# A change to a kernel

A Trainium2 kernel in raw Bass for eight cores. Each change is traced through the code before it is run; then its result is given, and at the end why.

## The inputs

From the reference program:

~~~python
kernel_name = 'mk_seq_postln_d1_jaxref_r8_890d24'
_drawn_inputs = setup_inputs
def setup_inputs(seed: int=0):
    np.random.seed(seed)
    _w = jnp.asarray
    def _L0_attn_setup():
        import jax, jax.numpy as jnp
        import numpy as np
        B, S, HID = (2, 256, 256)
        NH, D_NOPE, D_ROPE, D_Q, D_V, LORA = (16, 128, 64, 192, 128, 64)
        SCALE = D_Q ** (-0.5)
        EPS = 1e-06
        def _rms_norm(x, weight, eps=EPS):
            xf = x.astype(jnp.float32)
            var = jnp.mean(xf * xf, axis=-1, keepdims=True)
            return (weight * (xf * jax.lax.rsqrt(var + eps))).astype(x.dtype)
        def _rotate_half(x):
            half = x.shape[-1] // 2
            return jnp.concatenate([-x[..., half:], x[..., :half]], axis=-1)
        key = jax.random.key(seed)
        ks = jax.random.split(key, 5)
        return {'hidden_states': jax.random.normal(ks[0], (B, S, HID), dtype=jnp.float32), 'Wq': jax.random.normal(ks[1], (NH * D_Q, HID), dtype=jnp.float32) * 0.02, 'Wkva': jax.random.normal(ks[2], (LORA + D_ROPE, HID), dtype=jnp.float32) * 0.02, 'kv_a_norm_weight': jnp.ones((LORA,), dtype=jnp.float32), 'Wkvb': jax.random.normal(ks[3], (NH * (D_NOPE + D_V), LORA), dtype=jnp.float32) * 0.02, 'Wo': jax.random.normal(ks[4], (HID, NH * D_V), dtype=jnp.float32) * 0.02, 'cos': jnp.ones((1, D_ROPE), dtype=jnp.float32), 'sin': jnp.zeros((1, D_ROPE), dtype=jnp.float32)}
    _L0_attn_in = _L0_attn_setup()
    def _L0_ffn_setup():
        import jax, jax.numpy as jnp
        import numpy as np
        DIM_IN = 256
        DIM_HIDDEN = 1024
        key = jax.random.key(seed)
        k_x, k_g, k_u, k_d = jax.random.split(key, 4)
        s_in = 1.0 / np.sqrt(DIM_IN)
        s_hid = 1.0 / np.sqrt(DIM_HIDDEN)
        x = jax.random.normal(k_x, (4, 256, DIM_IN), dtype=jnp.float32)
        w_gate = jax.random.uniform(k_g, (DIM_HIDDEN, DIM_IN), jnp.float32, -s_in, s_in)
        w_up = jax.random.uniform(k_u, (DIM_HIDDEN, DIM_IN), jnp.float32, -s_in, s_in)
        w_down = jax.random.uniform(k_d, (DIM_IN, DIM_HIDDEN), jnp.float32, -s_hid, s_hid)
        return {'x': x, 'w_gate': w_gate, 'w_up': w_up, 'w_down': w_down}
    _L0_ffn_in = _L0_ffn_setup()
    _d = {'L0_attn_hidden_states': _L0_attn_in['hidden_states'], 'L0_attn_Wq': _L0_attn_in['Wq'], 'L0_attn_Wkva': _L0_attn_in['Wkva'], 'L0_attn_kv_a_norm_weight': _L0_attn_in['kv_a_norm_weight'], 'L0_attn_Wkvb': _L0_attn_in['Wkvb'], 'L0_attn_Wo': _L0_attn_in['Wo'], 'L0_attn_cos': _L0_attn_in['cos'], 'L0_attn_sin': _L0_attn_in['sin'], 'L0_ffn_w_gate': _L0_ffn_in['w_gate'], 'L0_ffn_w_up': _L0_ffn_in['w_up'], 'L0_ffn_w_down': _L0_ffn_in['w_down']}
    _x0 = _d['L0_attn_hidden_states']
    _d['L0_attn_hidden_states'] = jax.random.normal(jax.random.fold_in(jax.random.key(seed), 1), (8, 256, 256), dtype=_x0.dtype)
    del _x0
    return _d
def setup_inputs(seed=0):
    import zlib
    import numpy as np
    out = dict(_drawn_inputs(seed))
    spreads = {'L0_attn_kv_a_norm_weight': (1.0, 0.6),
     'L0_attn_cos': (1.0, 0.6),
     'L0_attn_sin': (0.0, 0.8)}
    factors = {'L0_attn_Wq': 8.0}
    for name, (base, spread) in spreads.items():
        noise = np.random.default_rng([zlib.crc32(name.encode()), seed]).standard_normal(out[name].shape)
        drawn = base * np.exp(spread * noise) if base else spread * noise
        out[name] = jnp.asarray(drawn.astype(out[name].dtype))
    for name, factor in factors.items():
        out[name] = (out[name] * factor).astype(out[name].dtype)
    return out
~~~

## The kernel

This version passes the check below. Parts that the changes do not touch are left out, as marked.

~~~python
from contextlib import ExitStack
import numpy as np
import concourse.bass as bass
from concourse import mybir
from concourse.alu_op_type import AluOpType as ALU
F32 = mybir.dt.float32
F32R = mybir.dt.float32r
ACT = mybir.ActivationFunctionType
N_CORES = 8
P = 128
S, HID = 256, 256
NH, NOPE, ROPE, DV, LORA = 16, 128, 64, 128, 64
DQ = NOPE + ROPE
FF = 1024
NT = S // P
NC = HID // P
NP = NH // 2
NJ = FF // P
NL = 4
ND = 2
WF = 2 * 2 * NC * P
A_SLOTS, B_SLOTS, F_SLOTS = 4, 3, 3
PROJECTED = {NP - 2: [0], NP - 1: [1, 2, 3]}
SPLIT_IN = [[], [0], [1], [2], [3], [4], [], []]
FIRST_POOL = 5
TURNED = 4
BY_TOKENS = 4
SCALE = float(DQ) ** -0.5
RMS_EPS = 1e-6
LN_EPS = 1e-5
MASKED = -3.0e38
TOP = 3.4e38
CAUSAL = 3 * P
WA_K, WA_PE, WA = 2 * HID, 2 * HID + 2 * LORA, 2 * HID + 2 * LORA + NC * 2 * ROPE
HALF = ROPE // 2
AT_SIN, AT_NORM, LINE = ROPE, 2 * ROPE, 2 * ROPE + LORA
ROW_SAME, ROW_SWAP, ROW = LORA, LORA + ROPE, LORA + 2 * ROPE
XW = NC * (S + P)
WB_O, WB = 2 * LORA, 2 * LORA + 2 * HID
def layer(nc, xw_in, x_in, line_in, wa, wb, wff, out):
    with ExitStack() as ctx:
        def sb(name, shape, dt=F32):
            return ctx.enter_context(nc.sbuf_tensor(name, shape, dt))
        def pb(name, shape):
            return ctx.enter_context(nc.psum_tensor(name, shape, F32))
        def sem(name):
            return ctx.enter_context(nc.semaphore(name))
        warm = sb("warm", [P, S], F32R)
        ident = sb("ident", [P, P])
# ... lines 50 to 62 left out
        b_hi, b_lo = (sb(f"b_{n}", [P, NP, HID], F32R) for n in ("hi", "lo"))
# ... lines 64 to 67 left out
        xt_hi, xt_lo = (sb(f"xt_{n}", [P, NC, S], F32R) for n in ("hi", "lo"))
        ckv = sb("ckv", [P, NT, P])
        squares = sb("squares", [P, NT, LORA])
        ssq, msq, rms = (sb(n, [P, NT]) for n in ("ssq", "msq", "rms"))
        kt = sb("kt", [P, P])
        kt_hi, kt_lo = (sb(f"kt_{n}", [P, S], F32R) for n in ("hi", "lo"))
        at = sb("at", [P, HID])
        q0 = sb("q0", [P, 2, 2, P])
        q1_hi, q1_lo = (sb(f"q1_{n}", [P, 2, 2, P], F32R) for n in ("hi", "lo"))
        prob = sb("prob", [P, 2, 2, CAUSAL])
        nmax, rowsum, rrow = (sb(n, [P, 2, 2, NT]) for n in ("nmax", "rowsum", "rrow"))
        pt = sb("pt", [P, 2, CAUSAL])
        o_hi, o_lo = (sb(f"o_{n}", [P, NP, S], F32R) for n in ("hi", "lo"))
        x_tok = sb("x_tok", [P, NT, HID])
        stats = sb("stats", [P, NT, 6])
        moments = sb("moments", [P, NT, 2])
        vareps, rstd = sb("vareps", [P, NT]), sb("rstd", [P, NT])
        x1, y = sb("x1", [P, NT, HID]), sb("y", [P, NT, HID])
# ... lines 86 to 91 left out
        s_ps = [pb(f"s_ps{h}", [P, 512]) for h in range(2)]
        t_ps = [pb(f"t_ps{h}", [P, 512]) for h in range(2)]
        o_ps = pb("o_ps", [P, 2, S])
        o_bank = o_ps[:, :, :].rearrange("p h s -> p (h s)")
        early_q_ps = o_ps
        a_ps = pb("a_ps", [P, 512])
        b_ps = pb("b_ps", [P, 512])
# ... lines 99 to 120 left out
        b_done, b_hi_ready, b_lo_ready = sem("b_done"), sem("b_hi_ready"), sem("b_lo_ready")
        at_done, at_ready = sem("at_done"), sem("at_ready")
        q_done, q_act_ready, q_lo_ready = sem("q_done"), sem("q_act_ready"), sem("q_lo_ready")
        s_done, max_ready, exp_ready, rrow_ready, prob_ready, t_done, pt_ready = (
            [sem(f"{n}{h}") for h in range(2)] for n in (
                "s_done", "max_ready", "exp_ready", "rrow_ready", "prob_ready", "t_done", "pt_ready"))
        o_done, o_hi_ready, o_lo_ready = (sem(n) for n in ("o_done", "o_hi_ready", "o_lo_ready"))
# ... lines 128 to 139 left out
        def a_fold(to, s):
            return to[:, :, 2 * s:2 * s + 2, 0:LORA]
        def a_rope(to, s):
            return to[:, :, 2 * s:2 * s + 2, LORA:P]
        def q_bank(s):
            return early_q_ps if s == 1 else q_ps
        def o_of_ps(s):
            return (s_ps[0] if s == NP - 2 else o_bank)[:, 0:S]
        def fold_bank(s):
            return s_ps[0] if s == 1 else a_ps
        def fold_of_ps(s):
            return fold_bank(s)[:, 0:NC * P].rearrange("p (c h l) -> p c h l", c=NC, h=2)
        def rope_of_raw(s):
            return wa_raw[:, s % A_SLOTS, WA_PE:WA].rearrange("p (c h d) -> p c h d", c=NC, h=2)
        def gu_of(parts, g, c, j):
            at = ((j % 2 * 2 + g) * NC + c) * P
            return parts[:, j // 2, at:at + P]
        def four_of(parts, g, c):
            return parts[:, 0:BY_TOKENS // 2, :].rearrange("p i (j g c f) -> p g c i j f", j=2, g=2, c=NC)[:, g, c, :, :, :]
        def unit(j):
            return j - BY_TOKENS + NT
        def chunk_of(parts, n):
            return parts[:, n // 2, n % 2 * (WF // 2):(n % 2 + 1) * (WF // 2)]
        def raw_of(n):
            return ff_raw[:, n // 2 % F_SLOTS, n % 2 * (WF // 2):(n % 2 + 1) * (WF // 2)]
        def dn_of(parts, j):
            return parts[:, NL + j // 4, j % 4 * HID:(j % 4 + 1) * HID]
        block = ctx.enter_context(nc.Block())
        @block.sync
        def _(sp):
            def load_a(s):
                if s >= A_SLOTS:
                    sp.wait_ge(a_done, s - A_SLOTS + 1)
                    sp.wait_ge(pe_lo_ready, s - A_SLOTS + 1)
                sp.dma_start(wa_raw[:, s % A_SLOTS, :], wa[s]).then_inc(wa_loaded[s], 16)
            def load_b(s):
                if s >= B_SLOTS:
                    sp.wait_ge(b_done, s - B_SLOTS + 1)
                sp.dma_start(wb_raw[:, s % B_SLOTS, :], wb[s]).then_inc(wb_loaded[s], 16)
            def load_f(i):
                if i >= F_SLOTS:
                    sp.wait_ge(gu_lo_ready, min(2 * (i - F_SLOTS + 1), FIRST_POOL))
                if i == F_SLOTS + 2:
                    sp.wait_ge(late_lo_ready, 1)
                sp.dma_start(ff_raw[:, i % F_SLOTS, :], wff[i]).then_inc(ff_loaded[i], 16)
            load_a(0)
            sp.dma_start(xw[:, :], xw_in).then_inc(xw_loaded, 16)
            for s in range(1, A_SLOTS):
                load_a(s)
            load_b(0)
            load_b(1)
            load_a(4)
            load_f(0)
            load_a(5)
            load_b(2)
            load_a(6)
            load_f(1)
            load_b(3)
            load_a(7)
            load_b(4)
            load_f(2)
# ... lines 201 to 212 left out
        def _(pe):
            def three(ps, w_hi, w_lo, m_hi, m_lo, start, stop):
                nc.tensor.matmul(ps, w_hi, m_hi, start=start, stop=False)
                nc.tensor.matmul(ps, w_hi, m_lo, start=False, stop=False)
                return nc.tensor.matmul(ps, w_lo, m_hi, start=False, stop=stop)
            def keep_busy(n, ps):
                for _ in range(n):
                    nc.tensor.matmul(ps[:, 0:S], warm[:, 0:P], warm[:, :], start=True, stop=True)
            def fold_a(s):
                pe.wait_ge(wa_loaded[s], 16)
                if s >= 2:
                    pe.wait_ge(a_lo_ready, 1 if s == 2 else s)
                for c in range(NC):
                    for h in range(2):
                        at = (c * 2 + h) * LORA
                        last = nc.tensor.matmul(fold_bank(s)[:, at:at + LORA],
                                                wa_raw[:, s % A_SLOTS, h * HID + c * P:h * HID + (c + 1) * P],
                                                wa_raw[:, s % A_SLOTS, WA_K + h * LORA:WA_K + (h + 1) * LORA],
                                                start=True, stop=True)
                last.then_inc(a_done, 1)
            def fold_turned(s):
                pe.wait_ge(wa_loaded[s], 16)
                for h in range(2):
                    last = nc.tensor.matmul(b_ps[h * LORA:(h + 1) * LORA, HID:2 * HID],
                                            wa_raw[:, s % A_SLOTS, WA_K + h * LORA:WA_K + (h + 1) * LORA],
                                            wa_raw[:, s % A_SLOTS, h * HID:(h + 1) * HID], start=True, stop=True)
                last.then_inc(at_done, 1)
            def turn_fold(s):
                pe.wait_ge(at_ready, s - TURNED + 1)
                pe.wait_ge(a_lo_ready, s)
                for c in range(NC):
                    last = nc.tensor.transpose(a_ps[:, c * P:(c + 1) * P], at[:, c * P:(c + 1) * P], ident[:, :])
                last.then_inc(a_done, 1)
            def queries(s):
                if s >= 2:
                    pe.wait_ge(q_lo_ready, 1 if s == 2 else s)
                pe.wait_ge(a_lo_ready, s + 1)
                pe.wait_ge(pe_lo_ready, s + 1)
                for h in range(2):
                    n = 2 * s + h
                    for c in range(NC):
                        if n == 0:
                            pe.wait_ge(xt_lo_ready[c], 1)
                        last = three(q_bank(s)[:, h, :], a_hi[:, c, n, :], a_lo[:, c, n, :], xt_hi[:, c, :], xt_lo[:, c, :],
                                     c == 0, c == NC - 1)
                last.then_inc(q_done, 1)
            def scores(s):
                pe.wait_ge(q_lo_ready, s + 1)
                i = s % 2
                for h in range(2):
                    if s >= 1:
                        pe.wait_ge(max_ready[h], s)
                    nc.tensor.matmul(s_ps[h][:, 0:P], q0[:, i, h, :], kt[:, :], start=True, stop=True)
                    last = three(s_ps[h][:, P:CAUSAL], q1_hi[:, i, h, :], q1_lo[:, i, h, :], kt_hi[:, :], kt_lo[:, :],
                                 True, True)
                    last.then_inc(s_done[h], 1)
            def transposes(s):
                for h in range(2):
                    if s >= 1:
                        pe.wait_ge(pt_ready[h], s)
                    pe.wait_ge(prob_ready[h], s + 1)
                    for i in range(3):
                        last = nc.tensor.transpose(t_ps[h][:, i * P:(i + 1) * P],
                                                   prob[:, s % 2, h, i * P:(i + 1) * P], ident[:, :])
                    last.then_inc(t_done[h], 1)
            def values(s):
                for h in range(2):
                    pe.wait_ge(pt_ready[h], s + 1)
                if s == NP - 2:
                    pe.wait_ge(max_ready[0], NP)
                elif s >= 1:
                    pe.wait_ge(o_lo_ready, min(s, NP - 2))
                for k in range(NT):
                    cols = slice(0, S) if k == 0 else slice(S, CAUSAL)
                    for h in range(2):
                        last = nc.tensor.matmul(o_of_ps(s)[h * LORA:(h + 1) * LORA, k * P:S], ckv[:, k, 0:LORA],
                                                pt[:, h, cols], start=(k == 0), stop=(k == NT - 1))
                last.then_inc(o_done, 1)
            def fold_b(s):
                pe.wait_ge(wb_loaded[s], 16)
                if s >= 1:
                    pe.wait_ge(b_lo_ready, s)
                for h in range(2):
                    last = nc.tensor.matmul(b_ps[h * LORA:(h + 1) * LORA, 0:HID],
                                            wb_raw[:, s % B_SLOTS, h * LORA:(h + 1) * LORA],
                                            wb_raw[:, s % B_SLOTS, WB_O + h * HID:WB_O + (h + 1) * HID],
                                            start=True, stop=True)
                last.then_inc(b_done, 1)
            def project(pairs, tiles=range(NT)):
                for s in pairs:
                    pe.wait_ge(o_lo_ready, s + 1)
                    pe.wait_ge(b_lo_ready, s + 1)
                    if s == 0:
                        pe.wait_ge(out_seeded, tiles[0] + 1)
                    for t in tiles:
                        cols = slice(t * P, (t + 1) * P)
                        last = three(out_ps[t][:, 0:HID], o_hi[:, s, cols], o_lo[:, s, cols], b_hi[:, s, :],
                                     b_lo[:, s, :], False, s == NP - 1)
                        if s == NP - 1:
                            last.then_inc(out_done, 1)
            def open_sums(ps):
                for t in range(NT):
                    last = nc.tensor.matmul(ps[t][:, 0:HID], warm[:, 0:P], warm[:, :], start=True, stop=False)
                return last
# ... lines 317 to 351 left out
            last.then_inc(kt_done, 1)
            queries(1)
            pe.wait_ge(kt_lo_ready, 1)
            scores(0)
            queries(2)
            fold_a(3)
            scores(1)
            fold_b(0)
            fold_turned(TURNED)
            for s in range(NP):
                transposes(s)
                if s + TURNED < NP:
                    turn_fold(s + TURNED)
                if s == NP - 3:
                    pe.wait_ge(q_lo_ready, NP)
                    open_sums(out_ps).then_inc(out_opened, 1)
                if s + 2 < NP:
                    scores(s + 2)
                if s + 3 < NP:
                    queries(s + 3)
                if s + 1 < NP:
                    fold_b(s + 1)
                if s + TURNED + 1 < NP:
                    fold_turned(s + TURNED + 1)
                project(PROJECTED.get(s, []), [0])
                values(s)
            project(range(4, NP), [0])
            project(range(NP - 1), [1])
            def turn(t):
                pe.wait_ge(x1_ready, t + 1)
                for c in range(NC):
                    last = nc.tensor.transpose(x1t_ps[t][:, c * P:(c + 1) * P], x1[:, t, c * P:(c + 1) * P],
                                               ident[:, :])
                last.then_inc(x1t_done, 1)
            def of_tokens(t, g):
                return slice(t * P, (t + 1) * P), tok_ps[t][g][:, 0:BY_TOKENS * P]
            def by_tokens_hi(t, g, between=None):
                if g == 0:
                    pe.wait_ge(gu_lo_ready, BY_TOKENS)
                    pe.wait_ge(x1t_hi_ready, t + 1)
                tok, ps = of_tokens(t, g)
                for c in range(NC):
                    nc.tensor.matmul(ps, x1t_hi[:, c, tok], four_of(ff_hi, g, c), start=(c == 0), stop=False)
                    if between is not None and c == NC - 1:
                        turn(between)
                    nc.tensor.matmul(ps, x1t_hi[:, c, tok], four_of(ff_lo, g, c), start=False, stop=False)
            def by_tokens_lo(t, g):
                if g == 0:
                    pe.wait_ge(x1t_lo_ready, t + 1)
                tok, ps = of_tokens(t, g)
                for c in range(NC):
                    last = nc.tensor.matmul(ps, x1t_lo[:, c, tok], four_of(ff_hi, g, c), start=False,
                                            stop=(c == NC - 1))
                if g == 1:
                    last.then_inc(gu_done, 1)
# ... lines 407 to 419 left out
            def turn_back():
                pe.wait_ge(h_ready, NT)
                for j in range(BY_TOKENS):
                    for t in range(NT):
                        at = j % 2 * S + t * P
                        last = nc.tensor.transpose(ht_ps[j // 2][:, at:at + P], h_tok[:, t, j * P:(j + 1) * P],
                                                   ident[:, :])
                    if j % 2:
                        last.then_inc(ht_done, 1)
# ... lines 429 to 448 left out
        def _(act):
            def copy(to, of):
                return nc.scalar.activation(to, of, ACT.Copy)
            def fold_hi(s):
                act.wait_ge(a_done, s + 1)
                copy(a_fold(a_hi, s), fold_of_ps(s)).then_inc(a_hi_ready, 1)
            def q_parts(s):
                act.wait_ge(q_done, s + 1)
                copy(q0[:, s % 2, :, :], q_bank(s)[:, :, 0:P])
                copy(q1_hi[:, s % 2, :, :], q_bank(s)[:, :, P:S]).then_inc(q_act_ready, 1)
            def exps(s, h):
                act.wait_ge(max_ready[h], s + 1)
                i = s % 2
                for t, cols in ((0, slice(0, P)), (1, slice(P, CAUSAL))):
                    last = nc.scalar.activation(prob[:, i, h, cols], prob[:, i, h, cols], ACT.Exp,
                                                bias=nmax[:, i, h, t:t + 1], scale=-1.0,
                                                accum_out=rowsum[:, i, h, t:t + 1])
                last.then_inc(exp_ready[h], 1)
            def pt_copy(s):
                act.wait_ge(t_done[0], s + 1)
                copy(pt[:, 0, :], t_ps[0][:, 0:CAUSAL]).then_inc(pt_ready[0], 1)
            def o_high(s):
                act.wait_ge(o_done, s + 1)
                copy(o_hi[:, s, :], o_of_ps(s)).then_inc(o_hi_ready, 1)
            def at_copy(s):
                act.wait_ge(at_done, s - TURNED + 1)
                copy(at[:, :], b_ps[:, HID:2 * HID]).then_inc(at_ready, 1)
            def b_high(s):
                act.wait_ge(b_done, s + 1)
                copy(b_hi[:, s, :], b_ps[:, 0:HID]).then_inc(b_hi_ready, 1)
            def out_seed(t):
                if t == 0:
                    act.wait_ge(x_loaded, 16)
                    act.wait_ge(out_opened, 1)
                copy(out_ps[t][:, 0:HID], x_tok[:, t, :]).then_inc(out_seeded, 1)
            def dn_seed(t):
                if t == 0:
                    act.wait_ge(dn_opened, 1)
                copy(dn_ps[t][:, 0:HID], x1[:, t, :]).then_inc(dn_seeded, 1)
            def gate_up_high(j):
                act.wait_ge(ff_loaded[j // 2], 16)
                copy(chunk_of(ff_hi, j), raw_of(j)).then_inc(gu_hi_ready, 1)
            act.dma_start(line[:, :], line_in).then_inc(line_loaded, 16)
            act.wait_ge(xw_loaded, 16)
            copy(xt_hi[:, 0, :], xt[:, 0, :]).then_inc(xt_hi_ready[0], 1)
            fold_hi(0)
            act.wait_ge(ckv_done, 1)
            for t in range(NT):
                last = nc.scalar.activation(squares[:, t, :], ckv_ps[:, t * P:t * P + LORA], ACT.Square,
# ... lines 498 to 503 left out
            fold_hi(2)
            act.wait_ge(kt_done, 1)
            copy(kt[:, :], kt_ps[:, 0:P])
            copy(kt_hi[:, :], kt_ps[:, 0:S]).then_inc(kt_hi_ready, 1)
            q_parts(1)
            for h in range(2):
                exps(0, h)
            q_parts(2)
            fold_hi(3)
            exps(1, 0)
            at_copy(TURNED)
            b_high(0)
            pt_copy(0)
            exps(1, 1)
            for s in range(NP):
                if s >= 1:
                    pt_copy(s)
                    o_high(s - 1)
                for j in SPLIT_IN[s]:
                    gate_up_high(j)
                if s == NP - 3:
                    for t in range(NT):
                        out_seed(t)
                if s + 2 < NP:
                    exps(s + 2, 0)
                if s == NP - 3:
                    b_high(s + 1)
                if s + 2 < NP:
                    exps(s + 2, 1)
                if s + 3 < NP:
                    q_parts(s + 3)
                if s + 4 < NP:
                    fold_hi(s + 4)
                if s + TURNED + 1 < NP:
                    at_copy(s + TURNED + 1)
                if s + 1 < NP and s != NP - 3:
                    b_high(s + 1)
            o_high(NP - 1)
            for t in range(NT):
                act.wait_ge(x1t_done, t + 1)
                copy(x1t_hi[:, :, t * P:(t + 1) * P], x1t_ps[t][:, 0:NC * P].rearrange("p (c s) -> p c s", c=NC))\
                    .then_inc(x1t_hi_ready, 1)
                act.wait_ge(x1_ready, t + 1)
                dn_seed(t)
            for t in range(NT):
                act.wait_ge(gu_done, t + 1)
                nc.scalar.activation(act_t[:, t, :], tok_ps[t][0][:, 0:BY_TOKENS * P], ACT.Tanh, scale=0.5)\
                    .then_inc(tanh_ready, 1)
            for j in range(BY_TOKENS, NJ + 1):
                if j < NJ:
                    act.wait_ge(gu_done, unit(j) + 1)
                    if j >= BY_TOKENS + 2:
                        act.wait_ge(h_ready, unit(j) - 1)
                    nc.scalar.activation(act_g[:, j % 2, :], gu_ps[j % len(gu_ps)][:, 0:S], ACT.Tanh, scale=0.5)\
                        .then_inc(tanh_ready, 1)
                if j - 1 >= BY_TOKENS:
                    act.wait_ge(h_ready, unit(j))
                    copy(h_hi[:, j - 1, :], h_sum[:, (j - 1) % 2, :]).then_inc(h_hi_ready, 1)
                if j == BY_TOKENS + 1:
                    for k in range(BY_TOKENS // 2):
                        act.wait_ge(ht_done, k + 1)
                        copy(h_hi[:, 2 * k:2 * k + 2, :], ht_ps[k][:, 0:2 * S]).then_inc(ht_hi_ready, 1)
        @block.vector
        def _(dve):
            tt, stt = nc.vector.tensor_tensor, nc.vector.scalar_tensor_tensor
            def low(to, of, high):
                return tt(to, of, high.bitcast(F32), ALU.subtract)
            def fold_lo(s):
                dve.wait_ge(a_hi_ready, s + 1)
                low(a_fold(a_lo, s), fold_of_ps(s), a_fold(a_hi, s)).then_inc(a_lo_ready, 1)
            def q_low(s):
                dve.wait_ge(q_act_ready, s + 1)
                low(q1_lo[:, s % 2, :, :], q_bank(s)[:, :, P:S], q1_hi[:, s % 2, :, :]).then_inc(q_lo_ready, 1)
            def maxima(s, h):
                dve.wait_ge(s_done[h], s + 1)
                if s == 0 and h == 0:
                    dve.wait_ge(mask_ready, 1)
                i = s % 2
                for t, cols in ((0, slice(0, P)), (1, slice(P, CAUSAL))):
                    last = nc.vector.tensor_tensor_reduce(
                        out=prob[:, i, h, cols], in0=s_ps[h][:, cols], in1=mask[:, (1 - t) * P:2 * P], scale=-SCALE,
                        scalar=TOP, op0=ALU.add, op1=ALU.min, accum_out=nmax[:, i, h, t:t + 1])
                last.then_inc(max_ready[h], 1)
            def row_reciprocals(s, h):
                dve.wait_ge(exp_ready[h], s + 1)
                nc.vector.reciprocal(rrow[:, s % 2, h, :], rowsum[:, s % 2, h, :]).then_inc(rrow_ready[h], 1)
            def pt_copy(s):
                dve.wait_ge(t_done[1], s + 1)
                nc.vector.tensor_copy(pt[:, 1, :], t_ps[1][:, 0:CAUSAL]).then_inc(pt_ready[1], 1)
            def o_low(s):
                dve.wait_ge(o_hi_ready, s + 1)
                low(o_lo[:, s, :], o_of_ps(s), o_hi[:, s, :]).then_inc(o_lo_ready, 1)
            def b_low(s):
                dve.wait_ge(b_hi_ready, s + 1)
                low(b_lo[:, s, :], b_ps[:, 0:HID], b_hi[:, s, :]).then_inc(b_lo_ready, 1)
            def gate_up_low(j):
                dve.wait_ge(gu_hi_ready, j + 1)
                low(chunk_of(ff_lo, j), raw_of(j), chunk_of(ff_hi, j)).then_inc(gu_lo_ready, 1)
            def moments_of(i, ps, done, t):
                dve.wait_ge(done, t + 1)
                nc.vector.bn_stats(stats[:, t, :], ps[t][:, 0:HID]).then_inc(stats_ready, 1)
                dve.wait_ge(stats_ready, i * NT + t + 1)
                nc.vector.bn_aggr(moments[:, t, :], stats[:, t, :]).then_inc(moments_ready, 1)
                dve.wait_ge(moments_ready, i * NT + t + 1)
                nc.vector.tensor_scalar(vareps[:, t:t + 1], moments[:, t, 1:2], LN_EPS, None, ALU.add)\
                    .then_inc(vareps_ready, 1)
            def scale_to(i, ps, t, to, ready):
                dve.wait_ge(rstd_ready, i * NT + t + 1)
                nc.vector.tensor_scalar(to[:, t, :], ps[t][:, 0:HID], moments[:, t, 0:1], rstd[:, t:t + 1],
                                        ALU.subtract, ALU.mult).then_inc(ready, 1)
            nc.vector.memset(warm[:, :].bitcast(F32), 0.0).then_inc(warm_ready, 1)
            nc.vector.memset(ones[:, :], 1.0)
            nc.vector.memset(row[:, :], 0.0).then_inc(row_products, 1)
            dve.wait_ge(line_loaded, 16)
            tt(cs_sq[:, :], line[:, 0:2 * ROPE], line[:, 0:2 * ROPE], ALU.mult).then_inc(row_products, 1)
# ... lines 619 to 629 left out
            dve.wait_ge(spread_done, 1)
            nc.vector.tensor_copy(spread[:, :], spread_ps[:, 0:ROW]).then_inc(spread_ready, 1)
            dve.wait_ge(xt_hi_ready[0], 1)
            low(xt_lo[:, 0, :], xt[:, 0, :], xt_hi[:, 0, :]).then_inc(xt_lo_ready[0], 1)
            fold_lo(0)
            dve.wait_ge(ssq_ready, 1)
            nc.vector.tensor_scalar(msq[:, :], ssq[:, :], 1.0 / LORA, RMS_EPS, ALU.mult, ALU.add).then_inc(msq_ready, 1)
            dve.wait_ge(ckv_ready, 1)
            dve.wait_ge(spread_ready, 1)
# ... lines 639 to 641 left out
            same = spread[:, ROW_SAME:ROW_SWAP].unsqueeze(1).broadcast_to([P, NT, ROPE])
            tt(ckv[:, :, LORA:P], k_raw[:, :, :], same, ALU.mult).then_inc(k_swapped, 1)
            dve.wait_ge(k_swapped, 1)
            tt(ckv[:, :, LORA:P], ckv[:, :, LORA:P], k_swap[:, :, :], ALU.add)
# ... lines 646 to 653 left out
            dve.wait_ge(kt_hi_ready, 1)
            low(kt_lo[:, :], kt_ps[:, 0:S], kt_hi[:, :]).then_inc(kt_lo_ready, 1)
            maxima(0, 0)
            q_low(1)
            maxima(0, 1)
            for h in range(2):
                row_reciprocals(0, h)
            q_low(2)
            fold_lo(3)
            for h in range(2):
                maxima(1, h)
            row_reciprocals(1, 0)
            pt_copy(0)
            b_low(0)
            for s in range(NP):
                if s >= 1:
                    pt_copy(s)
                if s >= NP - 3:
                    o_low(s - 1)
                if s + 2 < NP:
                    maxima(s + 2, 0)
                    if s == 0:
                        row_reciprocals(1, 1)
                    maxima(s + 2, 1)
                if 1 <= s < NP - 3:
                    o_low(s - 1)
                for j in SPLIT_IN[s]:
                    gate_up_low(j)
                if s + 2 < NP:
                    row_reciprocals(s + 2, 0)
                if s == NP - 3:
                    b_low(s + 1)
                if s + 2 < NP:
                    row_reciprocals(s + 2, 1)
                if s + 3 < NP:
                    q_low(s + 3)
                if s + 4 < NP:
                    fold_lo(s + 4)
                if s + 1 < NP and s != NP - 3:
                    b_low(s + 1)
            o_low(NP - 1)
            def x1t_low(t):
                cols = slice(t * P, (t + 1) * P)
                dve.wait_ge(x1t_hi_ready, t + 1)
                low(x1t_lo[:, :, cols], x1t_ps[t][:, 0:NC * P].rearrange("p (c s) -> p c s", c=NC), x1t_hi[:, :, cols])\
                    .then_inc(x1t_lo_ready, 1)
            moments_of(0, out_ps, out_done, 0)
# ... lines 701 to 705 left out
            def h_low(j):
                dve.wait_ge(h_hi_ready, j - BY_TOKENS + 1)
                low(h_lo[:, j, :], h_sum[:, j % 2, :], h_hi[:, j, :]).then_inc(h_lo_ready, 1)
            def ht_low(k):
                dve.wait_ge(ht_hi_ready, k + 1)
                low(h_lo[:, 2 * k:2 * k + 2, :], ht_ps[k][:, 0:2 * S], h_hi[:, 2 * k:2 * k + 2, :])\
                    .then_inc(ht_lo_ready, 1)
# ... lines 713 to 737 left out
        def _(pool):
            def keep(to, of):
                return nc.gpsimd.tensor_scalar(to, of, 1.0, 1.0, ALU.mult, ALU.mult)
            def low(to, of, high):
                return nc.gpsimd.tensor_tensor(to, of, high.bitcast(F32), ALU.subtract)
            def rope_parts(s):
                pool.wait_ge(wa_loaded[s], 16)
                keep(a_rope(a_hi, s), rope_of_raw(s)).then_inc(pe_hi_ready, 1)
                pool.wait_ge(pe_hi_ready, s + 1)
                low(a_rope(a_lo, s), rope_of_raw(s), a_rope(a_hi, s)).then_inc(pe_lo_ready, 1)
            def normalise(s, h):
                pool.wait_ge(rrow_ready[h], s + 1)
                i = s % 2
                for t, cols in ((0, slice(0, P)), (1, slice(P, CAUSAL))):
                    last = nc.gpsimd.tensor_scalar(prob[:, i, h, cols], prob[:, i, h, cols], rrow[:, i, h, t:t + 1],
                                                   1.0, ALU.mult, ALU.mult)
                last.then_inc(prob_ready[h], 1)
            def late_parts(j):
                pool.wait_ge(ff_loaded[j // 2], 16)
                keep(chunk_of(ff_hi, j), raw_of(j)).then_inc(late_hi_ready, 1)
                pool.wait_ge(late_hi_ready, j - FIRST_POOL + 1)
                low(chunk_of(ff_lo, j), raw_of(j), chunk_of(ff_hi, j)).then_inc(late_lo_ready, 1)
            def down_parts(n):
                pool.wait_ge(ff_loaded[NL + n // 2], 16)
                keep(chunk_of(ff_hi, NJ + n), raw_of(NJ + n)).then_inc(dn_hi_ready, 1)
                pool.wait_ge(dn_hi_ready, n + 1)
                low(chunk_of(ff_lo, NJ + n), raw_of(NJ + n), chunk_of(ff_hi, NJ + n)).then_inc(dn_lo_ready, 1)
            def inverse_roots(i):
                for t in range(NT):
                    pool.wait_ge(vareps_ready, i * NT + t + 1)
                    nc.gpsimd.tensor_tensor(rstd[:, t:t + 1], vareps[:, t:t + 1], mhalf[:, t:t + 1], ALU.pow)\
                        .then_inc(rstd_ready, 1)
            nc.gpsimd.memset(ident[:, :], 0.0).then_inc(zeroed, 1)
            pool.wait_ge(zeroed, 1)
            nc.gpsimd.affine_select(out=ident[:, :], in_=ident[:, :], compare_op=ALU.not_equal, fill=1.0, base=0,
# ... lines 773 to 781 left out
            pool.wait_ge(xt_hi_ready[1], 1)
            low(xt_lo[:, 1, :], xt[:, 1, :], xt_hi[:, 1, :]).then_inc(xt_lo_ready[1], 1)
            pool.wait_ge(msq_ready, 1)
            pool.wait_ge(mhalf_ready, 1)
            nc.gpsimd.tensor_tensor(rms[:, :], msq[:, :], mhalf[:, :], ALU.pow).then_inc(rms_ready, 1)
            rope_parts(1)
            rope_parts(2)
            rope_parts(3)
            for h in range(2):
                normalise(0, h)
            for s in range(NP):
                if s + 1 < NP:
                    for h in range(2):
                        normalise(s + 1, h)
                if s + 4 < NP:
                    rope_parts(s + 4)
            for j in range(FIRST_POOL, NJ - 1):
                late_parts(j)
            inverse_roots(0)
            late_parts(NJ - 1)
            for n in range(2 * ND):
                down_parts(n)
            inverse_roots(1)
def kernel(L0_attn_hidden_states, L0_attn_Wq, L0_attn_Wkva, L0_attn_kv_a_norm_weight, L0_attn_Wkvb, L0_attn_Wo,
# ... lines 806 to 808 left out
    def laid(a):
        return np.ascontiguousarray(a)
# ... lines 811 to 833 left out
    args = [nc.dram_tensor(name, a.shape, F32, kind="ExternalInput").ap() for name, a in cores[0].items()]
    out = nc.dram_tensor("out_dram", (S, HID), F32, kind="ExternalOutput").ap()
# ... lines 836 to 839 left out
~~~

## The check

Each version is built for the chip and then run in the instruction-level simulator with its race detector on. The run must end, and the outputs must be finite and agree with the reference within bounds. A version can fail by a data race, a semaphore race, a deadlock, NaN or inf, wrong values, a read of memory that it has not written, or a refusal by the build. The simulator fills memory that was never written with NaN and refuses most reads of bytes that still belong to an earlier tile.

## Change 1, to the kernel above

~~~diff
--- before.py
+++ after.py
@@ -20,8 +20,7 @@
 ND = 2
 WF = 2 * 2 * NC * P
 A_SLOTS, B_SLOTS, F_SLOTS = 4, 3, 3
-PROJECTED = {NP - 2: [0], NP - 1: [1, 2, 3]}
-SPLIT_IN = [[], [0], [1], [2], [3], [4], [], []]
+SPLIT_IN = {0: [0], 2: [1, 2], 4: [3, 4], 6: []}
 FIRST_POOL = 5
 TURNED = 4
 BY_TOKENS = 4
@@ -71,12 +70,12 @@
         ssq, msq, rms = (sb(n, [P, NT]) for n in ("ssq", "msq", "rms"))
         kt = sb("kt", [P, P])
         kt_hi, kt_lo = (sb(f"kt_{n}", [P, S], F32R) for n in ("hi", "lo"))
-        at = sb("at", [P, HID])
+        at = sb("at", [P, 2, HID])
         q0 = sb("q0", [P, 2, 2, P])
         q1_hi, q1_lo = (sb(f"q1_{n}", [P, 2, 2, P], F32R) for n in ("hi", "lo"))
         prob = sb("prob", [P, 2, 2, CAUSAL])
         nmax, rowsum, rrow = (sb(n, [P, 2, 2, NT]) for n in ("nmax", "rowsum", "rrow"))
-        pt = sb("pt", [P, 2, CAUSAL])
+        pt = sb("pt", [P, 2, 2, CAUSAL])
         o_hi, o_lo = (sb(f"o_{n}", [P, NP, S], F32R) for n in ("hi", "lo"))
         x_tok = sb("x_tok", [P, NT, HID])
         stats = sb("stats", [P, NT, 6])
@@ -143,12 +142,19 @@
             return to[:, :, 2 * s:2 * s + 2, LORA:P]
         def q_bank(s):
             return early_q_ps if s == 1 else q_ps
+        def half(s):
+            return slice(s % 2 * S, (s % 2 + 1) * S)
         def o_of_ps(s):
-            return (s_ps[0] if s == NP - 2 else o_bank)[:, 0:S]
+            return o_bank[:, half(s)]
+        def b_of_ps(s):
+            return b_ps[:, half(s + 1)]
+        def at_of_ps(s):
+            return s_ps[0][:, half(s)]
         def fold_bank(s):
             return s_ps[0] if s == 1 else a_ps
         def fold_of_ps(s):
-            return fold_bank(s)[:, 0:NC * P].rearrange("p (c h l) -> p c h l", c=NC, h=2)
+            cols = half(s) if s >= TURNED else slice(0, NC * P)
+            return fold_bank(s)[:, cols].rearrange("p (c h l) -> p c h l", c=NC, h=2)
         def rope_of_raw(s):
             return wa_raw[:, s % A_SLOTS, WA_PE:WA].rearrange("p (c h d) -> p c h d", c=NC, h=2)
         def gu_of(parts, g, c, j):
@@ -189,8 +195,8 @@
             load_b(0)
             load_b(1)
             load_a(4)
+            load_a(5)
             load_f(0)
-            load_a(5)
             load_b(2)
             load_a(6)
             load_f(1)
@@ -232,8 +238,9 @@
                 last.then_inc(a_done, 1)
             def fold_turned(s):
                 pe.wait_ge(wa_loaded[s], 16)
+                pe.wait_ge(max_ready[0], 2 if s < TURNED + 2 else 4)
                 for h in range(2):
-                    last = nc.tensor.matmul(b_ps[h * LORA:(h + 1) * LORA, HID:2 * HID],
+                    last = nc.tensor.matmul(at_of_ps(s)[h * LORA:(h + 1) * LORA, :],
                                             wa_raw[:, s % A_SLOTS, WA_K + h * LORA:WA_K + (h + 1) * LORA],
                                             wa_raw[:, s % A_SLOTS, h * HID:(h + 1) * HID], start=True, stop=True)
                 last.then_inc(at_done, 1)
@@ -241,7 +248,8 @@
                 pe.wait_ge(at_ready, s - TURNED + 1)
                 pe.wait_ge(a_lo_ready, s)
                 for c in range(NC):
-                    last = nc.tensor.transpose(a_ps[:, c * P:(c + 1) * P], at[:, c * P:(c + 1) * P], ident[:, :])
+                    last = nc.tensor.transpose(a_ps[:, half(s)][:, c * P:(c + 1) * P],
+                                               at[:, s % 2, c * P:(c + 1) * P], ident[:, :])
                 last.then_inc(a_done, 1)
             def queries(s):
                 if s >= 2:
@@ -258,6 +266,8 @@
                 last.then_inc(q_done, 1)
             def scores(s):
                 pe.wait_ge(q_lo_ready, s + 1)
+                if s in (2, 4):
+                    pe.wait_ge(at_ready, s)
                 i = s % 2
                 for h in range(2):
                     if s >= 1:
@@ -278,22 +288,20 @@
             def values(s):
                 for h in range(2):
                     pe.wait_ge(pt_ready[h], s + 1)
-                if s == NP - 2:
-                    pe.wait_ge(max_ready[0], NP)
-                elif s >= 1:
-                    pe.wait_ge(o_lo_ready, min(s, NP - 2))
+                if s >= 2:
+                    pe.wait_ge(o_lo_ready, s - s % 2)
                 for k in range(NT):
                     cols = slice(0, S) if k == 0 else slice(S, CAUSAL)
                     for h in range(2):
                         last = nc.tensor.matmul(o_of_ps(s)[h * LORA:(h + 1) * LORA, k * P:S], ckv[:, k, 0:LORA],
-                                                pt[:, h, cols], start=(k == 0), stop=(k == NT - 1))
+                                                pt[:, s % 2, h, cols], start=(k == 0), stop=(k == NT - 1))
                 last.then_inc(o_done, 1)
             def fold_b(s):
                 pe.wait_ge(wb_loaded[s], 16)
                 if s >= 1:
-                    pe.wait_ge(b_lo_ready, s)
+                    pe.wait_ge(b_lo_ready, s - (s + 1) % 2)
                 for h in range(2):
-                    last = nc.tensor.matmul(b_ps[h * LORA:(h + 1) * LORA, 0:HID],
+                    last = nc.tensor.matmul(b_of_ps(s)[h * LORA:(h + 1) * LORA, :],
                                             wb_raw[:, s % B_SLOTS, h * LORA:(h + 1) * LORA],
                                             wb_raw[:, s % B_SLOTS, WB_O + h * HID:WB_O + (h + 1) * HID],
                                             start=True, stop=True)
@@ -358,23 +366,37 @@
             scores(1)
             fold_b(0)
             fold_turned(TURNED)
-            for s in range(NP):
+            fold_turned(TURNED + 1)
+            for s in range(0, NP - 2, 2):
                 transposes(s)
-                if s + TURNED < NP:
-                    turn_fold(s + TURNED)
-                if s == NP - 3:
+                if s + 4 < NP:
+                    turn_fold(s + 4)
+                queries(s + 3)
+                scores(s + 2)
+                transposes(s + 1)
+                if s + 4 < NP:
+                    turn_fold(s + 5)
+                else:
                     pe.wait_ge(q_lo_ready, NP)
                     open_sums(out_ps).then_inc(out_opened, 1)
-                if s + 2 < NP:
-                    scores(s + 2)
-                if s + 3 < NP:
-                    queries(s + 3)
-                if s + 1 < NP:
-                    fold_b(s + 1)
-                if s + TURNED + 1 < NP:
-                    fold_turned(s + TURNED + 1)
-                project(PROJECTED.get(s, []), [0])
+                scores(s + 3)
+                if s + 4 < NP:
+                    queries(s + 4)
+                if s == 0:
+                    fold_turned(TURNED + 2)
+                    fold_turned(TURNED + 3)
+                fold_b(s + 1)
+                fold_b(s + 2)
                 values(s)
+                values(s + 1)
+            transposes(NP - 2)
+            project([0, 1], [0])
+            transposes(NP - 1)
+            project([2], [0])
+            fold_b(NP - 1)
+            values(NP - 2)
+            values(NP - 1)
+            project([3], [0])
             project(range(4, NP), [0])
             project(range(NP - 1), [1])
             def turn(t):
@@ -466,16 +488,16 @@
                 last.then_inc(exp_ready[h], 1)
             def pt_copy(s):
                 act.wait_ge(t_done[0], s + 1)
-                copy(pt[:, 0, :], t_ps[0][:, 0:CAUSAL]).then_inc(pt_ready[0], 1)
+                copy(pt[:, s % 2, 0, :], t_ps[0][:, 0:CAUSAL]).then_inc(pt_ready[0], 1)
             def o_high(s):
                 act.wait_ge(o_done, s + 1)
                 copy(o_hi[:, s, :], o_of_ps(s)).then_inc(o_hi_ready, 1)
             def at_copy(s):
-                act.wait_ge(at_done, s - TURNED + 1)
-                copy(at[:, :], b_ps[:, HID:2 * HID]).then_inc(at_ready, 1)
+                act.wait_ge(at_done, 2 if s < TURNED + 2 else 4)
+                copy(at[:, s % 2, :], at_of_ps(s)).then_inc(at_ready, 1)
             def b_high(s):
-                act.wait_ge(b_done, s + 1)
-                copy(b_hi[:, s, :], b_ps[:, 0:HID]).then_inc(b_hi_ready, 1)
+                act.wait_ge(b_done, min(s + 1 + s % 2, NP))
+                copy(b_hi[:, s, :], b_of_ps(s)).then_inc(b_hi_ready, 1)
             def out_seed(t):
                 if t == 0:
                     act.wait_ge(x_loaded, 16)
@@ -511,33 +533,46 @@
             q_parts(2)
             fold_hi(3)
             exps(1, 0)
-            at_copy(TURNED)
             b_high(0)
+            for s in (TURNED, TURNED + 1):
+                at_copy(s)
             pt_copy(0)
+            fold_hi(TURNED)
             exps(1, 1)
-            for s in range(NP):
-                if s >= 1:
+            for s in range(0, NP, 2):
+                if s >= 2:
                     pt_copy(s)
+                    if s + 4 < NP:
+                        fold_hi(s + 4)
+                    o_high(s - 2)
                     o_high(s - 1)
-                for j in SPLIT_IN[s]:
+                if s + 3 < NP:
+                    q_parts(s + 3)
+                for j in SPLIT_IN[s][:1]:
                     gate_up_high(j)
-                if s == NP - 3:
+                pt_copy(s + 1)
+                if s + 2 < NP:
+                    exps(s + 2, 0)
+                if s + 4 < NP:
+                    fold_hi(s + 5)
+                if s + 2 < NP:
+                    exps(s + 2, 1)
+                    for h in range(2):
+                        exps(s + 3, h)
+                for j in SPLIT_IN[s][1:]:
+                    gate_up_high(j)
+                if s + 4 < NP:
+                    q_parts(s + 4)
+                elif s + 2 < NP:
                     for t in range(NT):
                         out_seed(t)
+                if s == 0:
+                    for n in (TURNED + 2, TURNED + 3):
+                        at_copy(n)
+                b_high(s + 1)
                 if s + 2 < NP:
-                    exps(s + 2, 0)
-                if s == NP - 3:
-                    b_high(s + 1)
-                if s + 2 < NP:
-                    exps(s + 2, 1)
-                if s + 3 < NP:
-                    q_parts(s + 3)
-                if s + 4 < NP:
-                    fold_hi(s + 4)
-                if s + TURNED + 1 < NP:
-                    at_copy(s + TURNED + 1)
-                if s + 1 < NP and s != NP - 3:
-                    b_high(s + 1)
+                    b_high(s + 2)
+            o_high(NP - 2)
             o_high(NP - 1)
             for t in range(NT):
                 act.wait_ge(x1t_done, t + 1)
@@ -589,13 +624,13 @@
                 nc.vector.reciprocal(rrow[:, s % 2, h, :], rowsum[:, s % 2, h, :]).then_inc(rrow_ready[h], 1)
             def pt_copy(s):
                 dve.wait_ge(t_done[1], s + 1)
-                nc.vector.tensor_copy(pt[:, 1, :], t_ps[1][:, 0:CAUSAL]).then_inc(pt_ready[1], 1)
+                nc.vector.tensor_copy(pt[:, s % 2, 1, :], t_ps[1][:, 0:CAUSAL]).then_inc(pt_ready[1], 1)
             def o_low(s):
                 dve.wait_ge(o_hi_ready, s + 1)
                 low(o_lo[:, s, :], o_of_ps(s), o_hi[:, s, :]).then_inc(o_lo_ready, 1)
             def b_low(s):
                 dve.wait_ge(b_hi_ready, s + 1)
-                low(b_lo[:, s, :], b_ps[:, 0:HID], b_hi[:, s, :]).then_inc(b_lo_ready, 1)
+                low(b_lo[:, s, :], b_of_ps(s), b_hi[:, s, :]).then_inc(b_lo_ready, 1)
             def gate_up_low(j):
                 dve.wait_ge(gu_hi_ready, j + 1)
                 low(chunk_of(ff_lo, j), raw_of(j), chunk_of(ff_hi, j)).then_inc(gu_lo_ready, 1)
@@ -663,34 +698,43 @@
             for h in range(2):
                 maxima(1, h)
             row_reciprocals(1, 0)
+            b_low(0)
             pt_copy(0)
-            b_low(0)
-            for s in range(NP):
-                if s >= 1:
+            fold_lo(TURNED)
+            for s in range(0, NP, 2):
+                if s >= 2:
                     pt_copy(s)
-                if s >= NP - 3:
+                    if s + 4 < NP:
+                        fold_lo(s + 4)
+                    b_low(s - 1)
+                    b_low(s)
+                    o_low(s - 2)
                     o_low(s - 1)
-                if s + 2 < NP:
-                    maxima(s + 2, 0)
-                    if s == 0:
-                        row_reciprocals(1, 1)
-                    maxima(s + 2, 1)
-                if 1 <= s < NP - 3:
-                    o_low(s - 1)
-                for j in SPLIT_IN[s]:
+                if s + 3 < NP:
+                    q_low(s + 3)
+                if s == 0:
+                    row_reciprocals(1, 1)
+                for j in SPLIT_IN[s][:1]:
                     gate_up_low(j)
                 if s + 2 < NP:
+                    for h in range(2):
+                        maxima(s + 2, h)
+                pt_copy(s + 1)
+                if s + 4 < NP:
+                    fold_lo(s + 5)
+                if s + 2 < NP:
+                    maxima(s + 3, 0)
                     row_reciprocals(s + 2, 0)
-                if s == NP - 3:
-                    b_low(s + 1)
-                if s + 2 < NP:
+                    maxima(s + 3, 1)
                     row_reciprocals(s + 2, 1)
-                if s + 3 < NP:
-                    q_low(s + 3)
+                    for h in range(2):
+                        row_reciprocals(s + 3, h)
+                for j in SPLIT_IN[s][1:]:
+                    gate_up_low(j)
                 if s + 4 < NP:
-                    fold_lo(s + 4)
-                if s + 1 < NP and s != NP - 3:
-                    b_low(s + 1)
+                    q_low(s + 4)
+            b_low(NP - 1)
+            o_low(NP - 2)
             o_low(NP - 1)
             def x1t_low(t):
                 cols = slice(t * P, (t + 1) * P)
@@ -789,12 +833,14 @@
             rope_parts(3)
             for h in range(2):
                 normalise(0, h)
-            for s in range(NP):
-                if s + 1 < NP:
+            for h in range(2):
+                normalise(1, h)
+            for s in range(0, NP - 2, 2):
+                for n in (s + 2, s + 3):
+                    if n + 2 < NP:
+                        rope_parts(n + 2)
                     for h in range(2):
-                        normalise(s + 1, h)
-                if s + 4 < NP:
-                    rope_parts(s + 4)
+                        normalise(n, h)
             for j in range(FIRST_POOL, NJ - 1):
                 late_parts(j)
             inverse_roots(0)
~~~

### Trace

1. The hunks in order.
 - Constants: PROJECTED is removed and SPLIT_IN is keyed by even s.
 - Buffers: `at` and `pt` get two slots, so SBUF grows by 1 KiB + 3 KiB per partition.
 - Helpers: `o_of_ps` becomes halves of o_bank, `b_of_ps` halves of b_ps, `at_of_ps` halves of s_ps[0], and late folds use halves of a_ps.
 - SP: load_a(5) moves before load_f(0).
 - PE: waits of fold_turned, scores, values and fold_b change, and the loop now goes in pairs.
 - ACT and DVE: copies and lows are regrouped in pairs.
 - Pool: normalise and rope_parts are regrouped.

2. SP order. load_a(5) needs a_done >= 2 and pe_lo_ready >= 2. fold_a(0..3) all stand before the PE loop, and rope_parts(1..3) stand before the Pool's normalise(0). load_a(7) needs 4 and 4, both met before the loop. load_b(4) needs b_done >= 2, which fold_b(1) gives in trip s=0. The SP lines after load_f(2) are left out.

3. s_ps[0] as the turned-fold bank. fold_turned(4) and (5) wait `max_ready[0]` >= 2, so maxima(1,0) has read the bank. at_copy waits at_done >= 2, so both writes are over when ACT reads. scores(2) waits at_ready >= 2 before it writes. For 6 and 7 the numbers are max_ready[0] >= 4, at_done >= 4 and at_ready >= 4 before scores(4). The 512 columns are exactly one bank, and every handover is ordered.

4. `at` and a_ps. turn_fold(4) reads at[:,0] after at_ready >= 1 and turn_fold(5) reads at[:,1] after >= 2. at_copy(6) overwrites slot 0 after at_done >= 4, and those matmuls come after turn_fold(4) on PE, where matmuls complete in order by the Trainium skill's TensorE page. turn_fold(5) writes a_ps 256:512 only after a_lo_ready >= 5, so fold_lo(4) has left the bank. No write meets a reader there.

5. Is there a cycle in trip s=0?
 - PE: transposes(0), turn_fold(4), queries(3) (q_lo_ready 3), scores(2), transposes(1) (prob_ready 2, pt_ready 1), turn_fold(5), scores(3), queries(4), fold_turned(6,7), fold_b(1,2), values(0,1).
 - ACT: at_copy(4,5), pt_copy(0), fold_hi(4), exps(1,1), q_parts(3), pt_copy(1), exps(2,0), fold_hi(5), the remaining exps, q_parts(4), at_copy(6,7), b_high(1,2).
 - DVE: pt_copy(0), fold_lo(4), q_low(3), row_reciprocals(1,1), maxima(2), pt_copy(1), fold_lo(5), maxima(3).
 - normalise(1,1) needs exps(1,1), which waits only for turn_fold(4), earlier than transposes(1). The Pool does rope_parts(4) before normalise(2), so queries(4) gets pe_lo_ready 5. The trip proceeds.

6. Middle trip s=2. transposes(2) needs pt_ready 2 and prob_ready 3. turn_fold(6) needs at_ready 3 and a_lo_ready 6. fold_b(3) needs b_lo_ready 3, given by b_low(1) and b_low(2) at DVE's s=2. values(2) needs o_lo_ready 2, from o_low(0,1). In s=4, fold_b(5) needs 5 and values(4) needs 4, and both arrive from that trip's DVE head. At the end fold_b(7) needs 7 and values(6,7) need o_lo_ready 6, given by o_low(4,5) after pt_copy(6). No cycle shows in the printed lines.

7. prob, pt and q reuse. maxima(2) overwrites prob[:,0] after s_done 3, which follows transposes(0) on PE. pt_copy(2) overwrites pt[:,0] after t_done 3, and transposes(2) follows values(0). q_parts(3) overwrites q slot 1 after q_done 4, from queries(3), which follows scores(1). The slots hold.

8. b_ps. fold_b(1) writes columns 0:256 and fold_b(2) writes 256:512 of one bank. b_high(1) waits `min(s + 1 + s % 2, NP)` = 3, so ACT does not read while PE is still writing the other half. fold_b(3) waits b_lo_ready 3. No PE write overlaps a read. However, b_high(2) on ACT can overlap b_low(1) on DVE: both are reads of one bank, and the PSUM page counts read against read as a collision too.

9. o_bank. o_ps is [P, 2, S] in fp32, 2 KiB, so both halves are one bank. values(s) writes half(s) on all four quadrants. o_high keeps `act.wait_ge(o_done, s + 1)`, with no pair rounding like b_high has. Can PE write one half while ACT reads the other? At s=2, o_high(0) stands after pt_copy(2), which waits t_done[0] >= 3; transposes(2) comes after values(1) on PE, so values(1) is complete. The same holds for trips s=4 and s=6, through pt_copy(4) and pt_copy(6).

10. The tail is different. ACT's last trip gives pt_copy(6), o_high(4), o_high(5), pt_copy(7), b_high(7) (b_done >= 8), then `o_high(NP - 2)`. That waits o_done >= 7, the increment at the end of values(6). PE's order is fold_b(7), values(6), values(7). values(7) waits pt_ready >= 8 and o_lo_ready >= 6, both already met for values(6), so it starts directly behind. No wait in o_high(6) covers values(7), and none in values(7) covers o_high(6).

11. The overlap follows: ACT copies o_bank[:, 0:256] while PE's four fp32 matmuls of values(7) write o_bank[:, 256:512], the same bank and the same quadrants. The PSUM page states that the bank and quadrant decide, not the address, and that nothing arbitrates. The removed code put values(NP - 2) in s_ps[0] with a wait on max_ready[0] >= NP, so the two last results lay in different banks. That separation is gone.

12. Do the has_written bits also suffer? values(7) starts with `start=(k == 0)`, clearing the bits of the whole bank × quadrants, while values(6) has already finished its k=1 matmul. Data stay. Within a value pair h=0 and h=1 write different quadrants. Sums are safe.

13. Remaining places. open_sums waits q_lo_ready 8, and queries(7) had waited a_lo_ready 8. out_seed follows out_opened. SPLIT_IN gives chunks 0, 1, 2, 3, 4 in the same order on ACT and DVE. project([0, 1], [0]) waits out_seeded 1. rope_parts covers 4 to 7. Operands remain legal: no Pool access to PSUM was added.

14. Weighing: waits resolve and values should be right, but the tail leaves a PSUM write and a read of one bank unordered, and the timing puts them side by side because o_done 7 fires just as values(7) begins. The paired b and o reads of ACT and DVE add a weaker read-against-read conflict, met earlier if it is counted. Both point to a bank conflict as the forecast. The doubt is only whether disjoint columns in one bank are reported.

Verdict before the run: it fails with a data race (chance of passing: 24 in 100).

### Result

The version failed with a data race.

~~~text
PsumBankConflict: PSUM bank conflict (core 0): DVE READ(o_ps) and the earlier Activation READ(o_ps) both use PSUM bank 5, partitions 0-31, and nothing orders them: the earlier instruction is Activation instruction #53 and engine DVE is only synchronized with Activation instructions through #52.
Prior Instruction I-913 : ACT Activation wait:S[o_done]>=2 out=[dt.float32r@o_hi_set+256:[[2048, 128], [1, 256]]] in=[dt.float32@o_ps_set+256:[[512, 128], [1, 256]], 0, 1, 0] func=ActivationFunctionType.Copy  update:S[o_hi_ready]++1
Current Instruction I-1140 : DVE TensorTensor wait:S[o_hi_ready]>=1 out=[dt.float32r@o_lo_set:[[2048, 128], [1, 256]]] in=[dt.float32@o_ps_set:[[512, 128], [1, 256]], dt.float32@o_hi_set:[[2048, 128], [1, 256]]] op=AluOpType.subtract  update:S[o_lo_ready]++1
~~~

## Trying a fix

Step 14 names this paired read, and steps 10 and 11 its tail sibling. I-1140 is `o_low(0)`, I-913 `o_high(1)`; count 1 orders only `o_high(0)`, Activation #52. A repair can await both highs, likewise for `b_low`, and both `values`.

~~~diff
--- before.py
+++ after.py
@@ -491,5 +491,5 @@
                 copy(pt[:, s % 2, 0, :], t_ps[0][:, 0:CAUSAL]).then_inc(pt_ready[0], 1)
             def o_high(s):
-                act.wait_ge(o_done, s + 1)
+                act.wait_ge(o_done, s + 2 - s % 2)
                 copy(o_hi[:, s, :], o_of_ps(s)).then_inc(o_hi_ready, 1)
             def at_copy(s):
@@ -627,8 +627,8 @@
                 nc.vector.tensor_copy(pt[:, s % 2, 1, :], t_ps[1][:, 0:CAUSAL]).then_inc(pt_ready[1], 1)
             def o_low(s):
-                dve.wait_ge(o_hi_ready, s + 1)
+                dve.wait_ge(o_hi_ready, s + 2 - s % 2)
                 low(o_lo[:, s, :], o_of_ps(s), o_hi[:, s, :]).then_inc(o_lo_ready, 1)
             def b_low(s):
-                dve.wait_ge(b_hi_ready, s + 1)
+                dve.wait_ge(b_hi_ready, min(s + 1 + s % 2, NP))
                 low(b_lo[:, s, :], b_of_ps(s), b_hi[:, s, :]).then_inc(b_lo_ready, 1)
             def gate_up_low(j):
~~~

Each shared bank now passes in pairs from PE to ACT to DVE, and `values` and `fold_b` already wait for the lows before reuse. The largest counts are 8 for `o_done`, `o_hi_ready` and `b_hi_ready`, all reached. The highs of a pair stand side by side on ACT, so no new cycle shows. The remaining risk is a fault that this one hid, likely in left-out tail lines that reuse PSUM banks. Chance of passing: 84 in 100.

The patched version passed the check.

The run confirms that the reported pair is gone; no chip run was made. No run tested the three changed lines apart, so the tail and `b_ps` changes are not proven alone. The patch cures the fault and gives up ACT's copy of one half beside PE's or DVE's work on the other. "Each shared bank now passes in pairs" is false: late folds pass `a_ps` singly. "Likely in left-out tail lines" was a guess. No further place shows.

## Why change 1 failed

The rule stands in the message and on the PSUM page: two engines in one bank and quadrant collide, reads against reads and disjoint columns included. The old kernel kept one result in o_bank until `o_lo_ready`, and put that of values(NP - 2) in s_ps[0], so `o_high(s)` could not meet `o_low(s - 1)` in one bank. That page measured ScalarE read against VectorE read raising the error and returning wrong data, so the fault is real on a chip whenever the two reads overlap in time.

The trace in hindsight. The forecast was right, but steps 10 and 11 rested it on another pair; the reported one appears in step 14 as "weaker".
Step 8, "b_high(2) on ACT can overlap b_low(1)": false. DVE's `fold_lo(6)` before it waits `a_hi_ready` >= 7, which ACT gives after b_high(2). The exposed pairs are b_low(3) with b_high(4) and b_low(5) with b_high(6), since no fold_lo stands before those lows in their trips.
Step 10, "both already met for values(6)": values(6) waits `pt_ready` >= 7, not 8.
Step 5, "waits only for turn_fold(4)": exps(1,1) itself waits `max_ready[1]` >= 2.
Step 14's doubt about disjoint columns is settled: they are reported.
By the code the tail race and the exposed b_ps reads were real; no run reported either. The patched version has neither: o_high(6) waits for `o_done` >= 8, and b_low(3) waits for `b_hi_ready` >= 5 and b_low(5) for 7.
Step 2 rested partly on left-out lines.

To carry over. When two results come to share one PSUM bank and quadrant, check each engine's access to one half against every other engine's read or write of the other half, and see that waits order the two, whichever comes first. Passing the halves as a pair is one way; `a_ps` passes them singly and is ordered too.
